# A change to a kernel

A Trainium2 kernel in raw Bass. Each change is traced through the code before it is run; then its result is given, and at the end why.

## The inputs

The reference program's inputs, by name, type and shape:

~~~text
x: float32 [2, 1024, 256]
ctx_1024: float32 [2, 77, 256]
mask_Bx1xS2_if1: int32 [2, 1, 77]
L0_attn_w_attn: float32 [256, 768]
L0_attn_b_attn: float32 [768]
L0_attn_w_proj: float32 [256, 256]
L0_attn_b_proj: float32 [256]
L0_xattn_Wq: float32 [256, 256]
L0_xattn_bq: float32 [256]
L0_xattn_Wk: float32 [256, 256]
L0_xattn_bk: float32 [256]
L0_xattn_Wv: float32 [256, 256]
L0_xattn_bv: float32 [256]
L0_xattn_Wo: float32 [256, 256]
L0_xattn_bo: float32 [256]
L0_ffn_centroids: float32 [8, 256]
L0_ffn_ln_g: float32 [8, 256]
L0_ffn_ln_b: float32 [8, 256]
L0_ffn_w1: float32 [8, 1024, 256]
L0_ffn_b1: float32 [8, 1024]
L0_ffn_w2: float32 [8, 256, 1024]
L0_ffn_b2: float32 [8, 256]
L1_attn_W_qkv: float32 [256, 3072]
L1_attn_b_qkv: float32 [3072]
L1_attn_W_out: float32 [1024, 256]
L1_attn_b_out: float32 [256]
L1_xattn_w_q: float32 [256, 256]
L1_xattn_b_q: float32 [256]
L1_xattn_w_k: float32 [256, 256]
L1_xattn_b_k: float32 [256]
L1_xattn_w_v: float32 [256, 256]
L1_xattn_b_v: float32 [256]
L1_xattn_w_o: float32 [256, 256]
L1_xattn_b_o: float32 [256]
L1_ffn_ln1_w: float32 [256]
L1_ffn_ln2_w: float32 [256]
L1_ffn_wq: float32 [256, 256]
L1_ffn_wk: float32 [256, 256]
L1_ffn_wv: float32 [256, 256]
L1_ffn_wo: float32 [256, 256]
L1_ffn_gate_w: float32 [8, 256]
L1_ffn_w1: float32 [8, 512, 256]
L1_ffn_w2: float32 [8, 256, 512]
L1_ffn_w3: float32 [8, 512, 256]
~~~

## The kernel

This version passes the check below. Parts that the changes do not touch are left out, as marked.

~~~python
import numpy as np
import concourse.bass as bass
from concourse import mybir
from contextlib import ExitStack
F32 = mybir.dt.float32
BF16 = mybir.dt.bfloat16
I32 = mybir.dt.int32
ALU = mybir.AluOpType
ACT = mybir.ActivationFunctionType
AX = mybir.AxisListType
B, S, D = 2, 1024, 256
T = B * S
P = 128
NT = T // P
KD = D // P
C = 256
NC = T // C
CT = C // P
SC = 77
HEADS = 16
E = 8
R = 256
NEG = -1.0e30
MASKED = -4.0e9
EPS = 1e-5
def two_halves(eng, n, step):
    step((0, 0, 0), None)
    step((1, 1, 0), (0, 0, 0))
    with eng.Fori(0, n // 2 - 1) as i:
        step((2 * i + 2, 0, i + 1), (2 * i + 1, 1, i))
        step((2 * i + 3, 1, i + 1), (2 * i + 2, 0, i + 1))
    step(None, (n - 1, 1, n // 2 - 1))
def in_stages(eng, n, step):
    step((0, 0, 0), None, None)
    step((1, 1, 0), (0, 0, 0), None)
    step((2, 0, 1), (1, 1, 0), (0, 0, 0))
    with eng.Fori(0, n // 2 - 2) as i:
        step((2 * i + 3, 1, i + 1), (2 * i + 2, 0, i + 1), (2 * i + 1, 1, i))
        step((2 * i + 4, 0, i + 2), (2 * i + 3, 1, i + 1), (2 * i + 2, 0, i + 1))
    step((n - 1, 1, n // 2 - 1), (n - 2, 0, n // 2 - 1), (n - 3, 1, n // 2 - 2))
    step(None, (n - 1, 1, n // 2 - 1), (n - 2, 0, n // 2 - 1))
    step(None, None, (n - 1, 1, n // 2 - 1))
def in_thirds(eng, n, step):
    assert (n - 2) % 3 == 0
    step((0, 0, 0), None)
    step((1, 1, 0), (0, 0, 0))
    with eng.Fori(0, (n - 2) // 3) as i:
        step((3 * i + 2, 2, i), (3 * i + 1, 1, i))
        step((3 * i + 3, 0, i + 1), (3 * i + 2, 2, i))
        step((3 * i + 4, 1, i + 1), (3 * i + 3, 0, i + 1))
    step(None, (n - 1, 1, (n - 2) // 3))
def wait(eng, sem, value):
    if not isinstance(value, int) or value > 0:
        eng.wait_ge(sem, value)
class Stage:
    def __init__(self, nc, name):
        self.nc, self.name, self.ctx, self.sems = nc, name, ExitStack(), []
    def __enter__(self):
        return self
    def __exit__(self, *_):
        if self.sems:
            self.nc.clear_and_free_semaphores(self.sems)
            self.nc.all_engine_barrier()
        self.ctx.close()
    def sb(self, name, shape, dt=F32):
        return self.ctx.enter_context(self.nc.sbuf_tensor(f"{self.name}_{name}", shape, dt))
    def ps(self, name, shape, dt=F32):
        return self.ctx.enter_context(self.nc.psum_tensor(f"{self.name}_{name}", shape, dt))
    def sem(self, name):
        self.sems.append(self.nc.alloc_semaphore(name=f"{self.name}_{name}"))
        return self.sems[-1]
    def block(self):
        return self.nc.Block()
def setup_stage(nc, G, x):
    with Stage(nc, "init") as st:
        filled, shaped, loaded, done = st.sem("filled"), st.sem("shaped"), st.sem("loaded"), st.sem("done")
        mS = st.sb("maskS", [P, P])
        mT = st.sb("maskT", [P, P])
        with st.block() as block:
            @block.sync
            def _(sp):
                sp.dma_start(G["X"][:], x.rearrange("(t p) d -> p t d", p=P)).then_inc(loaded, 16)
                sp.wait_ge(loaded, 16)
            @block.gpsimd
            def _(pool):
                for t in (G["ident"], mS, mT, G["sel16"], G["sel64"]):
                    pool.memset(t[:], 0.0).then_inc(filled, 1)
                pool.memset(G["eps"][:], EPS)
                pool.memset(G["lower"][:], 1.0).then_inc(filled, 1)
                pool.memset(G["ones"][:], 1.0)
                pool.wait_ge(filled, 6)
                def select(t, view, pattern, base, mult, op, fill):
                    pool.affine_select(out=view, in_=view, compare_op=op, fill=fill, base=base,
                                       pattern=pattern, channel_multiplier=mult).then_inc(shaped, 1)
                select(None, G["ident"][:], [[-1, P]], 0, 1, ALU.not_equal, 1.0)
                select(None, mS[:], [[-1, P]], 0, 1, ALU.is_ge, NEG)
                select(None, mT[:], [[1, P]], 0, -1, ALU.is_ge, NEG)
                select(None, G["sel16"][:].rearrange("p (a r) -> p a r", r=32), [[-32, 4], [0, 32]], -16, 1,
                       ALU.not_equal, 1.0)
                select(None, G["sel64"][:], [[0, 64]], -64, 1, ALU.not_equal, 1.0)
                select(None, G["lower"][:], [[1, P]], 0, -1, ALU.is_gt, 0.0)
            @block.vector
            def _(dve):
                dve.wait_ge(shaped, 6)
                dve.tensor_copy(G["identb"][:], G["ident"][:])
                dve.tensor_copy(G["maskS"][:], mS[:])
                dve.tensor_copy(G["maskT"][:], mT[:]).then_inc(done, 1)
def token_stage(nc, G, tag, *, norm, attn=None, resid=None, units=(), rope=False, wide=None,
                wf=None, bf=None, fscale=None, wv=None, bv=None, heads_group=4, hd=16, outs=None, gate=None,
                ln2=None):
    kf = attn[1].shape[0] // P if attn else 0
    narrow = attn is not None and len(attn[0].shape) == 4
    n_units = len(units)
    n_rot = n_units if rope else 0
    v_cols = wv.shape[1] if wv is not None else 0
    v_parts = max(1, v_cols // 512)
    n_rows_units = CT * v_parts if wv is not None else (CT if gate is not None else 0)
    NU = n_units + n_rot + n_rows_units
    SETS = [list(range(s, min(s + 4, n_units))) for s in range(0, n_units, 4)]
    NS = len(SETS)
    USET = len(SETS[0]) if SETS else 0
    RP = 4 if NU >= 4 else 2
    assert 2 * NU % RP == 0 and (NS <= 1 or NS % 2 == 0)
    passes = 1 if norm in ("ln", "rms") else 2
    dve_frees = [u >= n_units + n_rot or rope for u in range(NU)]
    with Stage(nc, tag) as st:
        if attn:
            ot = [st.sb(f"attnT{p}", [P, kf, C]) for p in range(2)]
            wo = st.sb("wo", [P, kf, D])
            bo = st.sb("bo", [P, CT, D])
        nf = wf.shape[1] if wf is not None else 0
        wfs = st.sb("wf", [P, KD, nf]) if nf else None
        bfs = st.sb("bf", [P, nf // P]) if bf is not None else None
        fsc = st.sb("fscale", [P, KD]) if fscale is not None else None
        wvs = st.sb("wv", [P, KD, v_cols]) if wv is not None else None
        bvs = st.sb("bv", [P, v_cols]) if bv is not None else None
        wg = st.sb("wg", [P, KD, E]) if gate is not None else None
        ln2s = st.sb("ln2", [P, CT, D]) if ln2 is not None else None
        if rope:
            cos = st.sb("cos", [P, T])
            sin = st.sb("sin", [P, T])
            t1 = st.sb("t1", [P, 4, C])
            t2 = st.sb("t2", [P, 4, C])
        xn = [st.sb(f"xn{p}", [P, CT, D]) for p in range(2)]
        xT = [st.sb(f"xT{p}", [P, KD, C]) for p in range(2)]
        stats = st.sb("stats", [P, CT, 6])
        mv = st.sb("mv", [P, CT, 2])
        ms = st.sb("ms", [P, CT, 2])
        sd = st.sb("sd", [P, CT, 1])
        rs = st.sb("rs", [P, CT, 1])
        if NS:
            fo = [st.sb(f"f{p}", [P, USET, C]) for p in range(2)]
        if NS and wide is None:
            rr = [st.sb(f"r{p}", [P, USET, C]) for p in range(2)]
            parts = [st.sb(f"parts{p}", [P, USET, 3, C], BF16) for p in range(2)]
        HPG = v_cols // hd if wv is not None else 0
        if HPG:
            vst = [st.sb(f"v{p}", [P, CT, HPG, hd + 1]) for p in range(2)]
        psY = [st.ps(f"psY{p}", [P, CT, D]) for p in range(2)]
        psX = [st.ps(f"psX{p}", [P, CT, KD, P]) for p in range(2)]
        psP = [st.ps(f"psP{p}", [P, 512]) for p in range(RP)]
        w_ld, o_ld = st.sem("weights_loaded"), [st.sem(f"attn_loaded{p}") for p in range(2)]
        y_ready, y_free = st.sem("y_ready"), st.sem("y_free")
        var_ready, sd_ready = st.sem("var_ready"), st.sem("sd_ready")
        xn_ready, turned, xT_ready = st.sem("xn_ready"), st.sem("turned"), st.sem("xT_ready")
        pu_ready, act_free, dve_free = st.sem("proj_ready"), st.sem("proj_free_act"), st.sem("proj_free_dve")
        parts_ready = st.sem("parts_ready")
        f_out = [st.sem(f"f_stored{p}") for p in range(2)]
        v_out = [st.sem(f"v_stored{p}") for p in range(2)]
        kept = st.sem("kept")
        loads = []
        if attn:
            loads += [(wo[:], attn[1].rearrange("(k p) n -> p k n", p=P))]
            if attn[2] is not None:
                loads += [(bo[:, t, :], attn[2].partition_broadcast(P)) for t in range(CT)]
        if nf:
            loads += [(wfs[:], wf.rearrange("(k p) n -> p k n", p=P))]
        if bf is not None:
            loads += [(bfs[:], bf)]
        if fscale is not None:
            loads += [(fsc[:], fscale)]
        if wv is not None:
# ... lines 183 to 192 left out
        def set_buffer(piece, s):
            c, p, r = piece
            return (p, r) if NS == 1 else (s % 2, c * (NS // 2) + s // 2)
# ... lines 196 to 235 left out
            def _(sp):
                for dst, src in loads:
                    sp.dma_start(dst, src).then_inc(w_ld, 16)
                def step(front, back):
                    if front and attn:
                        c, p, r = front
                        wait(sp, y_ready, c - 1)
                        if narrow:
                            view = attn[0].rearrange("(k e) o f t -> e k o f t", e=2)
                            for e in range(2):
                                sp.dma_start(ot[p][64 * e:64 * (e + 1), :, :],
                                             view[e, :, bass.ds(r, 1), :, C * p:C * (p + 1)].rearrange(
                                                 "k o f t -> f (k o) t")).then_inc(o_ld[p], 16)
                        else:
                            sp.dma_start(ot[p][:], attn[0][:, bass.ds(c * C, C)].rearrange("(k p) t -> p k t", p=P)
                                         ).then_inc(o_ld[p], 16)
                    if back and wide is not None:
                        store(sp, back)
                two_halves(sp, NC, step)
                if wide is not None:
                    all_stored(sp)
                sp.wait_ge(w_ld, n_loads)
            @block.gpsimd
            def _(pool):
                if outs is None and not NS or wide is not None:
                    return
                two_halves(pool, NC, lambda front, back: store(pool, back) if back else None)
                all_stored(pool)
# ... lines 264 to 326 left out
            def _(act):
                def step(front, back):
                    if front:
                        c, p, r = front
                        for q in range(passes):
                            act.wait_ge(var_ready, c * passes + q + 1)
                            src = mv[:, :, 1:2] if not (norm == "rms" or (norm == "ln_rms" and q)) else ms[:, :, 1:2]
                            act.activation(sd[:], src, ACT.Sqrt, bias=G["eps"][:]).then_inc(sd_ready, 1)
                    if back:
                        c, p, r = back
                        if isinstance(c, int) and c == 0:
                            act.wait_ge(w_ld, n_loads)
                        for s in range(NS):
                            b, uses = set_buffer(back, s)
                            us = SETS[s]
                            if not rope:
                                wait(act, f_out[b], uses * store_per_use)
                                for i, u in enumerate(us):
                                    act.wait_ge(pu_ready, c * NU + u + 1)
                                    slot = (p * NU + u) % RP
                                    bias = bfs[:, u:u + 1] if bf is not None else 0.0
                                    act.activation(fo[b][:, i, :], psP[slot][:, 0:C], ACT.Identity if bf is not None
                                                   else ACT.Copy, bias=bias).then_inc(act_free, 1)
                    if front:
                        c, p, r = front
                        act.wait_ge(turned, c + 1)
                        wait(act, pu_ready, (c - 1) * NU)
                        if fscale is None:
                            act.activation(xT[p][:].rearrange("p k (t q) -> p t k q", q=P), psX[p][:], ACT.Copy
                                           ).then_inc(xT_ready, 1)
                        else:
                            act.activation(xT[p][:, 0, :].rearrange("p (t q) -> p t q", q=P), psX[p][:, :, 0, :],
                                           ACT.Copy, scale=fsc[:, 0:1])
                            act.activation(xT[p][:, 1, :].rearrange("p (t q) -> p t q", q=P), psX[p][:, :, 1, :],
                                           ACT.Copy, scale=fsc[:, 1:2]).then_inc(xT_ready, 1)
                two_halves(act, NC, step)
# ... lines 363 to 482 left out
def context_stage(nc, G, tag, ctxT, wk, bk, wv, bv, mask, k_out, v_out, mask_out):
    W = B * SC
# ... lines 485 to 500 left out
            def _(sp):
                sp.dma_start(cT[:], ctxT.rearrange("(k p) t -> p k t", p=P)).then_inc(loaded, 16)
                sp.dma_start(wks[:], wk.rearrange("(k p) n -> p k n", p=P)).then_inc(loaded, 16)
                sp.dma_start(wvs[:], wv.rearrange("(k p) n -> p k n", p=P)).then_inc(loaded, 16)
                sp.dma_start(bks[:], bk).then_inc(loaded, 16)
                sp.dma_start(bvs[:], bv.partition_broadcast(SC)).then_inc(loaded, 16)
                if mask is not None:
                    sp.dma_start(mi[:], mask.rearrange("b a s -> (b a s)").partition_broadcast(P)).then_inc(loaded, 16)
                sp.wait_ge(done, 1)
                for hg in range(HEADS // 4):
                    at = hg % 2 * 64
                    for b in range(B):
                        sp.dma_start(k_out[:, hg, b].rearrange("i f s -> f i s"),
                                     parts[at:at + 64, hg // 2, :, b * SC:(b + 1) * SC]).then_inc(stored, 16)
                for b in range(B):
                    sp.dma_start(v_out[:, b].rearrange("g p x -> p g x"),
                                 v[:, b].rearrange("p (g h) x -> p g (h x)", h=4)).then_inc(stored, 16)
                if mask is not None:
                    for hg in range(HEADS // 4):
                        sp.dma_start(mask_out[hg * B:(hg + 1) * B].rearrange("(a b) h s -> a b h s", a=1), mb[:]
                                     ).then_inc(stored, 16)
                sp.wait_ge(stored, 16 * (HEADS // 4 * B + B + (HEADS // 4 if mask is not None else 0)))
            @block.tensor
            def _(pe):
                pe.wait_ge(loaded, 16 * (n - 1))
                for m in range(KD):
                    for k in range(KD):
                        pe.matmul(psK[m][:, 0:W], wks[:, k, m * P:(m + 1) * P], cT[:, k, :], start=(k == 0),
                                  stop=(k == KD - 1))
                for b in range(B):
                    for k in range(KD):
                        mm = pe.matmul(psV[b][0:SC, 0:D], cT[:, k, b * SC:(b + 1) * SC], wvs[:, k, :],
                                       start=(k == 0), stop=(k == KD - 1))
                mm.then_inc(ready, 1)
            @block.vector
            def _(dve):
                dve.memset(v[:, :, :, 16:17], 1.0)
                dve.wait_ge(loaded, 16 * (n - 1))
                if mask is not None:
                    dve.tensor_scalar(mf[:], mi[:], 0.0, None, ALU.not_equal)
                    dve.drain()
                    for b in range(B):
                        for h in range(4):
                            dve.tensor_scalar(mb[:, b, h, :], mf[0:1, b * SC:(b + 1) * SC], -MASKED, MASKED,
                                              ALU.mult, ALU.add)
                dve.wait_ge(ready, 1)
                for m in range(KD):
                    dve.tensor_scalar(f[:, m, :], psK[m][:, 0:W], bks[:, m:m + 1], None, ALU.add)
                    if mask is not None:
                        dve.drain()
                        dve.tensor_tensor(f[:, m, :], f[:, m, :], mf[:], ALU.mult)
                dve.drain()
                dve.tensor_copy(parts[:, :, 0, :], f[:])
                dve.drain()
                dve.tensor_tensor(r[:], f[:], parts[:, :, 0, :], ALU.subtract)
                dve.drain()
                dve.tensor_copy(parts[:, :, 1, :], r[:])
                dve.drain()
                dve.tensor_tensor(parts[:, :, 2, :], r[:], parts[:, :, 1, :], ALU.subtract)
                for b in range(B):
                    ins = dve.tensor_tensor(v[:, b, :, 0:16], psV[b][0:SC, 0:D].rearrange("p (h r) -> p h r", r=16),
                                            bvs[:].rearrange("p (h r) -> p h r", r=16), ALU.add)
                dve.drain()
                dve.memset(G["tick"][:], 0.0).then_inc(done, 1)
Q_PARTS = (0, 0, 1, 1, 0, 2)
K_PARTS = (0, 1, 0, 1, 2, 0)
def spread(costs_front, costs_back, first):
    work, total = np.cumsum(costs_back[first:]), sum(costs_front)
    done = np.cumsum(costs_front)
    return [0] * first + [int(np.searchsorted(done, w / work[-1] * total * (1 + 1e-9), side="right")) for w in work]
def attention_stage(nc, G, tag, *, q, k, v, o, causal=False, cross=False, mask=None, sums=None):
    H, hd = 4, 16
    n_groups = (HEADS // H) * B
    KT = [(0, SC)] if cross else [(i * P, P) for i in range(S // P)]
    NK = SC if cross else S
    QT = S // P
# ... lines 577 to 581 left out
    NS = len(units1)
    ugs = [(qh, i, max(0, k0 - 512 * qh) if causal else 0) for qh in range(2) for i, (k0, _) in enumerate(KT)
           if not causal or k0 < 512 * (qh + 1)]
    NUG, NST = len(ugs), len(ugs) * H
    HALF = [ug[0] for ug in ugs].index(1) * H
    RING = 3
    VC = H * (hd + 1)
    VT = 1 if cross else QT
    n_turns = 1 if cross else 2
    TR = H * QT // n_turns
    if not cross:
        due = spread([(t + 1) * P if causal else S for t, _ in units1],
                     [512 - ugs[u // H][2] for u in range(NST)], 0)
        INVERT_AT = NS // 2 if causal else NS // 4
    with Stage(nc, tag) as st:
# ... lines 597 to 625 left out
        stored = [st.sem(f"stored{p}") for p in range(3)]
        n_ld = 2 * len(Q_PARTS) + (mask is not None) + 1
        with st.block() as block:
            @block.sync
# ... lines 630 to 693 left out
            def _(pool):
                for p in (1, 2):
                    pool.memset(ks[p][base:K2], 1.0)
                    pool.drain()
                    if mask is not None:
                        pool.memset(qs[p][base:K2], 1.0)
                        pool.drain()
                if sums is not None:
                    pool.memset(rec[:], 0.0)
                    pool.drain()
                pool.memset(pool_tick[:], 0.0).then_inc(ones_set[1], 1)
                def step(front, back):
                    if back:
                        g, p, r = back
                        if sums is not None:
                            pool.wait_ge(inv_in, 16 * H * (g + 1))
                        else:
                            pool.wait_ge(rec_done, g + 1)
                        wait(pool, stored[p], r * H * 16)
                        pool.tensor_tensor(on[p][:], osb[p][:], rec[:], ALU.mult).then_inc(o_done, 1)
                        pool.wait_ge(o_done, g + 1)
                        for h in range(H):
                            pool.dma_start(o.rearrange("g o f t -> (g o) f t")[bass.ds(2 * g, 2), 16 * h:16 * h + 16]
                                           .rearrange("a f t -> f a t"),
                                           on[p][32 * h:32 * h + 16, :].rearrange("f (a t) -> f a t", a=2)
                                           ).then_inc(stored[p], 16)
                in_thirds(pool, n_groups, step)
                for p in range(3):
                    pool.wait_ge(stored[p], (n_groups - p + 2) // 3 * H * 16)
            @block.tensor
            def _(pe):
# ... lines 725 to 753 left out
                def rows_units(front, first, last):
                    for s in range(first, last):
                        rows_unit(front, s)
                        if n_turns == 2 and s == NS // 2:
                            turn_max(front, 0)
                def turn_max(front, w):
                    g = front[0]
                    pe.wait_ge(s_free, g * NS + (w + 1) * NS // n_turns)
                    part = (mx[:] if n_turns == 1 else mx[:, w:w + 1]).rearrange("p a h t -> p (a h t)")
                    pe.transpose(ps1[1][0:TR, 0:P], part, G["ident"][:]).then_inc(mt_ready, 1)
# ... lines 764 to 805 left out
                def step(front, back):
                    if front and (cross or not back):
                        pe.wait_ge(ld[front[1]], 16 * n_ld * (front[2] + 1))
                        rows_units(front, 0, NS)
                    if not back:
# ... lines 811 to 818 left out
                    for u in range(NST):
# ... lines 820 to 831 left out
                        if front and due[u] > s:
                            if s == 0:
                                pe.wait_ge(ld[front[1]], 16 * n_ld * (front[2] + 1))
                            rows_units(front, s, due[u])
                            s = due[u]
# ... lines 837 to 843 left out
            def _(act):
                def step(front, back):
                    if not back:
                        return
                    g, p, r = back
                    for u in range(NST):
                        ug, h = u // H, u % H
                        qh, i, c0 = ugs[ug]
                        rows = KT[i][1]
                        act.wait_ge(st_ready, g * NST + u + 1)
                        if h == 0 and ug >= RING:
                            act.wait_ge(pv_done, g * NUG + ug - RING + 1)
                        act.activation(pr[ug % RING][0:rows, h, c0:512], ps2[u % 2][0:rows, 0:512 - c0], ACT.Exp,
                                       scale=scale).then_inc(ex_done, 1)
                    act.wait_ge(pv_done, (g + 1) * NUG)
                    wait(act, o_done, g - 1)
                    act.activation(osb[p][:], psO[:], ACT.Copy).then_inc(o_copied, 1)
                in_thirds(act, n_groups, step)
# ... lines 862 to 921 left out
def wide_attention_stage(nc, G, tag, *, q, k, v, o):
    hd = 64
    n_groups = HEADS * B
    QT = S // P
    scale = float(hd) ** -0.5
    NS = QT
    NST = 2 * QT
    RING = 8
    NADD = NST - 2
    added_at = lambda u: u + 1 if u < 2 else u - 1
    FIRST_ROWS, LAST_ROWS = 5, 13
    due = [min(NS, max(0, -(-NS * (u + 1 - FIRST_ROWS) // (LAST_ROWS - FIRST_ROWS)))) for u in range(NST)]
    TURN = LAST_ROWS + 1
    with Stage(nc, tag) as st:
# ... lines 936 to 959 left out
        stored = [st.sem(f"stored{p}") for p in range(2)]
        n_ld = 2
        with st.block() as block:
            @block.sync
            def _(sp):
                sp.wait_ge(ones_set, 1)
                def step(front, back):
                    if front:
                        g, p, r = front
                        feats, cols = bass.ds(r * 64, 64), slice(p * S, (p + 1) * S)
                        wait(sp, st_ready, (g - 1) * NST)
                        sp.dma_start(kf[p][0:64, :], k[feats, cols]).then_inc(ld[p], 16)
                        sp.dma_start(qf[p][0:64, :], q[feats, cols]).then_inc(ld[p], 16)
                        wait(sp, pv_done, (g - 1) * QT)
                        sp.dma_start(vs[p][:].rearrange("p t x -> p (t x)"),
                                     v[bass.ds(r, 1), :, p * QT:(p + 1) * QT, :].rearrange("g p t x -> p (g t x)")
                                     ).then_inc(vld[p], 16)
                        sp.wait_ge(neg_ready, g + 1)
                        sp.dma_start(qf[p][64:65, :].rearrange("p (t q) -> p t q", q=P),
                                     neg[p][:]).then_inc(mld[p], 16)
                two_halves(sp, n_groups, step)
            @block.gpsimd
            def _(pool):
                def step(front, back):
                    if back:
                        g, p, r = back
                        for u in range(2, NST):
                            i, h = u // 2, u % 2
                            if i == 1:
                                wait(pool, lb_ready, g)
                            elif h == 0:
                                pool.drain()
                            pool.wait_ge(ex_done, g * NST + u + 1)
                            pool.tensor_tensor(sums[h][:], pr[h][:] if i == 1 else sums[h][:], pr[u % RING][:],
                                               ALU.add).then_inc(added, 1)
                            if u == NST // 2 and (not isinstance(g, int) or g > 0):
                                store(g - 1, 1 - p, r if p else r - 1)
                        if not front:
                            store(g, p, r)
                def store(g, p, r):
                    pool.wait_ge(o_done, g + 1)
                    for h in range(2):
                        pool.dma_start(o[bass.ds(r * 64, 64), p * S + 512 * h:p * S + 512 * (h + 1)],
                                       on[p][64 * h:64 * (h + 1), :]).then_inc(stored[p], 16)
                two_halves(pool, n_groups, step)
                for p in range(2):
                    pool.wait_ge(stored[p], n_groups // 2 * 2 * 16)
            @block.tensor
            def _(pe):
                pe.wait_ge(ones_set, 1)
                def rows_unit(front, s):
                    g, p, r = front
                    if s == 0:
                        pe.wait_ge(cast, g + 1)
                    if s >= 2:
                        pe.wait_ge(s_free, g * NS + s - 1)
                    elif s == 1:
                        wait(pe, neg_ready, g)
                    else:
                        wait(pe, s_free, g * NS - 1)
                    for a in range(0, S, 512):
                        mm = pe.matmul(ps1[s % 2][:, a:a + 512], qs[:, s * P:(s + 1) * P], ks[:, a:a + 512],
                                       start=True, stop=True)
                    mm.then_inc(s_ready, 1)
                def turn_max(front):
                    pe.wait_ge(s_free, (front[0] + 1) * NS)
                    pe.transpose(ps1[1][0:QT, 0:P], mx[:], G["ident"][:]).then_inc(mt_ready, 1)
                def cols_unit(back, u):
                    g, p, r = back
                    i, h = u // 2, u % 2
                    if u >= 2:
                        pe.wait_ge(ex_done, g * NST + u - 1)
                    pe.matmul(ps2[u % 2][:], kf[p][:, i * P:(i + 1) * P], qf[p][:, 512 * h:512 * (h + 1)],
                              start=True, stop=True).then_inc(st_ready, 1)
                def values_unit(back, i):
                    g, p, r = back
                    pe.wait_ge(ex_done, g * NST + 2 * i + 2)
                    if i == 0:
                        pe.wait_ge(vld[p], 16 * (r + 1))
                        wait(pe, o_copied, g)
                    for h in range(2):
                        mm = pe.matmul(psO[64 * h:64 * (h + 1), :], vs[p][:, i, 0:hd], pr[(2 * i + h) % RING][:],
                                       start=(i == 0), stop=(i == QT - 1))
                    mm.then_inc(pv_done, 1)
                def spread_sums(g):
                    pe.wait_ge(added, (g + 1) * NADD)
                    wait(pe, rec_done, g)
                    for h in range(2):
                        mm = pe.matmul(psL[64 * h:64 * (h + 1), :], G["ones"][:, 0:64], sums[h][:],
                                       start=True, stop=True)
                    mm.then_inc(lb_ready, 1)
                def step(front, back):
                    if not back:
                        for s in range(NS):
                            rows_unit(front, s)
                        turn_max(front)
                        return
                    g, p, r = back
                    later = not isinstance(g, int) or g > 0
                    s = 0
                    pe.wait_ge(mld[p], 16 * (r + 1))
                    for u in range(NST):
                        cols_unit(back, u)
                        if u == 1 and later:
                            spread_sums(g - 1)
                        if u % 2 and u >= 3:
                            values_unit(back, u // 2 - 1)
                        if front:
                            for s in range(s, due[u]):
                                rows_unit(front, s)
                            s = due[u]
                            if u == TURN:
                                turn_max(front)
                    values_unit(back, QT - 1)
                    if not front:
                        spread_sums(g)
                two_halves(pe, n_groups, step)
            @block.scalar
            def _(act):
                def step(front, back):
                    if not back:
                        return
                    g, p, r = back
                    for u in range(NST):
                        act.wait_ge(st_ready, g * NST + u + 1)
                        if u >= RING:
                            act.wait_ge(pv_done, g * QT + (u - RING) // 2 + 1)
                            act.wait_ge(added, g * NADD + added_at(u - RING))
                        elif not isinstance(g, int) or g > 0:
                            last = max(w for w in range(NST) if w % RING == u)
                            act.wait_ge(pv_done, g * QT - QT + last // 2 + 1)
                            act.wait_ge(added, g * NADD - NADD + added_at(last))
                        act.activation(pr[u % RING][:], ps2[u % 2][:], ACT.Exp, scale=scale).then_inc(ex_done, 1)
                    act.wait_ge(pv_done, (g + 1) * QT)
                    wait(act, o_done, g)
                    act.activation(osb[:], psO[:], ACT.Copy).then_inc(o_copied, 1)
                two_halves(act, n_groups, step)
            @block.vector
            def _(dve):
                for p in range(2):
                    dve.memset(kf[p][64:65, :], 1.0)
                dve.drain()
                dve.memset(G["tick"][:], 0.0).then_inc(ones_set, 1)
                def normalize(g, p, r):
                    dve.wait_ge(lb_ready, g + 1)
                    dve.reciprocal(rec[:], psL[:]).then_inc(rec_done, 1)
                    dve.drain()
                    wait(dve, stored[p], r * 2 * 16)
                    dve.wait_ge(o_copied, g + 1)
                    dve.tensor_tensor(on[p][:], osb[:], rec[:], ALU.mult).then_inc(o_done, 1)
                def step(front, back):
                    if front:
                        g, p, r = front
                        if back and (not isinstance(g, int) or g > 1):
                            normalize(g - 2, p, r - 1)
                        dve.wait_ge(ld[p], 16 * n_ld * (r + 1))
                        wait(dve, s_ready, g * NS)
                        dve.tensor_copy(qs[:], qf[p][0:hd, :])
                        dve.tensor_copy(ks[:], kf[p][0:hd, :]).then_inc(cast, 1)
                        for s in range(NS):
                            dve.wait_ge(s_ready, g * NS + s + 1)
                            dve.tensor_reduce(mx[:, s:s + 1], ps1[s % 2][:], AX.X, ALU.max).then_inc(s_free, 1)
                        wait(dve, mld[p], 16 * r)
                        dve.wait_ge(mt_ready, g + 1)
                        dve.tensor_scalar(neg[p][:], ps1[1][0:QT, 0:P], -1.0, None, ALU.mult).then_inc(neg_ready, 1)
                    elif back:
                        g, p, r = back
                        normalize(g - 1, 1 - p, r)
                        normalize(g, p, r)
                two_halves(dve, n_groups, step)
def n_pieces(K):
    n = K * T // R + E - 1
    return n + n % 2
def route_stage(nc, G, tag, K, rows, sorted_rows, table, place, weight):
    NJ = n_pieces(K)
    KN = K * NT
    with Stage(nc, tag) as st:
        lg = G["logits"]
        iota_i, iota = st.sb("iota_i", [P, NT, E], I32), st.sb("iota", [P, NT, E])
        start_i, starts = st.sb("start_i", [P, NJ], I32), st.sb("starts", [P, NJ])
        top = st.sb("top", [P, K, NT])
        eq, cand, l2 = st.sb("eq", [P, NT, E]), st.sb("cand", [P, NT, E]), st.sb("l2", [P, NT, E])
        first = st.sb("first", [P, NT])
        oh = st.sb("onehot", [P, KN, E])
        tot = [st.sb(f"tot{i}", [P, KN, E]) for i in range(2)]
        count, count_i = st.sb("count", [P, E]), st.sb("count_i", [P, E], I32)
        basee = st.sb("base", [P, E])
        pos = st.sb("pos", [P, KN, E])
        posr = st.sb("posr", [P, KN])
        ex, owner = st.sb("ex", [P, NT]), st.sb("owner", [P, NJ])
        ge = st.sb("ge", [P, NJ])
        zero = st.sb("zero", [P, 2, D])
        psB, psT_ = st.ps("before", [P, KN * E]), st.ps("totals", [P, KN * E])
        iotas, oh_ready, counted = st.sem("iotas"), st.sem("oh_ready"), st.sem("counted")
        exp_in, exp_out = st.sem("exp_in"), st.sem("exp_out")
        zeroed, cleared, placed, sent = st.sem("zeroed"), st.sem("cleared"), st.sem("placed"), st.sem("sent")
        with st.block() as block:
            @block.gpsimd
            def _(pool):
                pool.iota(iota_i[:], pattern=[[0, NT], [1, E]], base=0, channel_multiplier=0)
                pool.iota(start_i[:], pattern=[[R, NJ]], base=0, channel_multiplier=0).then_inc(iotas, 1)
                pool.wait_ge(placed, 1)
                pool.wait_ge(cleared, NJ * 16)
                for k in range(K):
                    for t in range(NT):
                        pool.indirect_dma_start(
                            sorted_rows, bass.IndirectOffsetOnAxis(ap=place[:, k * NT + t:k * NT + t + 1], axis=0),
                            rows[:, t, :], None).then_inc(sent, 16)
                pool.wait_ge(sent, K * NT * 16)
            @block.sync
            def _(sp):
                sp.wait_ge(zeroed, 1)
                for j in range(NJ):
                    sp.dma_start(sorted_rows[j * R:(j + 1) * R, :].rearrange("(t p) d -> p t d", p=P), zero[:]
                                 ).then_inc(cleared, 16)
                sp.wait_ge(cleared, NJ * 16)
            @block.tensor
            def _(pe):
                pe.wait_ge(oh_ready, 1)
                flat = oh[:].rearrange("p s e -> p (s e)")
                pe.matmul(psB[:], G["lower"][:], flat, start=True, stop=True)
                pe.matmul(psT_[:], G["ones"][:], flat, start=True, stop=True).then_inc(counted, 1)
            @block.scalar
            def _(act):
                act.wait_ge(exp_in, 1)
                act.activation(ex[:], first[:], ACT.Exp).then_inc(exp_out, 1)
            @block.vector
            def _(dve):
                def op(ins):
                    dve.drain()
                op(dve.memset(zero[:], 0.0))
                dve.memset(G["tick"][:], 0.0).then_inc(zeroed, 1)
                dve.wait_ge(iotas, 1)
                op(dve.tensor_copy(iota[:], iota_i[:]))
                op(dve.tensor_copy(starts[:], start_i[:]))
                op(dve.tensor_copy(l2[:], lg[:]))
                for k in range(K):
                    sel = oh[:, k * NT:(k + 1) * NT, :]
                    op(dve.tensor_reduce(top[:, k, :], l2[:], AX.X, ALU.max))
                    op(dve.tensor_tensor(eq[:], l2[:], top[:, k, :].unsqueeze(2).broadcast_to([P, NT, E]), ALU.is_equal))
                    op(dve.tensor_scalar(cand[:], iota[:], -float(E), None, ALU.add))
                    op(dve.tensor_tensor(cand[:], cand[:], eq[:], ALU.mult))
                    op(dve.tensor_reduce(first[:], cand[:], AX.X, ALU.min))
                    op(dve.tensor_scalar(first[:], first[:], float(E), None, ALU.add))
                    op(dve.tensor_tensor(sel, iota[:], first[:].unsqueeze(2).broadcast_to([P, NT, E]), ALU.is_equal))
                    if k + 1 < K:
                        op(dve.scalar_tensor_tensor(l2[:].rearrange("p t e -> p (t e)"), sel.rearrange("p t e -> p (t e)"),
                                                    NEG, l2[:].rearrange("p t e -> p (t e)"), ALU.mult, ALU.add))
                dve.memset(G["tick"][:], 0.0).then_inc(oh_ready, 1)
                if K == 1:
                    op(dve.tensor_scalar(first[:], top[:, 0, :], -1.0, None, ALU.mult))
                else:
                    op(dve.tensor_tensor(first[:], top[:, 1, :], top[:, 0, :], ALU.subtract))
                dve.memset(G["tick"][:], 0.0).then_inc(exp_in, 1)
                dve.wait_ge(counted, 1)
                op(dve.tensor_copy(tot[0][:].rearrange("p s e -> p (s e)"), psT_[:]))
                a, d = 0, 1
                while d < KN:
                    dve.tensor_copy(tot[1 - a][:, 0:d, :], tot[a][:, 0:d, :])
                    op(dve.tensor_tensor(tot[1 - a][:, d:, :], tot[a][:, d:, :], tot[a][:, 0:KN - d, :], ALU.add))
                    a, d = 1 - a, 2 * d
                op(dve.tensor_scalar(count_i[:], tot[a][:, KN - 1, :], float(R - 1), None, ALU.add))
                shift = R.bit_length() - 1
                op(dve.tensor_scalar(count_i[:], count_i[:], shift, shift, ALU.logical_shift_right,
                                     ALU.logical_shift_left))
                op(dve.tensor_copy(count[:], count_i[:]))
                op(dve.memset(basee[:], 0.0))
                for e in range(1, E):
                    op(dve.tensor_tensor(basee[:, e:e + 1], basee[:, e - 1:e], count[:, e - 1:e], ALU.add))
                op(dve.tensor_tensor(pos[:], psB[:].rearrange("p (s e) -> p s e", e=E),
                                     basee[:].unsqueeze(1).broadcast_to([P, KN, E]), ALU.add))
                op(dve.tensor_tensor(pos[:, 1:, :], pos[:, 1:, :], tot[a][:, 0:KN - 1, :], ALU.add))
                op(dve.tensor_tensor(pos[:], pos[:], oh[:], ALU.mult))
                op(dve.tensor_reduce(posr[:], pos[:], AX.X, ALU.add))
                op(dve.tensor_copy(place[:], posr[:]))
                dve.memset(G["tick"][:], 0.0).then_inc(placed, 1)
                op(dve.memset(owner[:], 0.0))
                for e in range(1, E):
                    op(dve.tensor_scalar(ge[:], starts[:], basee[:, e:e + 1], None, ALU.is_ge))
                    op(dve.tensor_tensor(owner[:], owner[:], ge[:], ALU.add))
                op(dve.tensor_copy(table[:], owner[0:1, :]))
                dve.wait_ge(exp_out, 1)
                op(dve.tensor_scalar(first[:], ex[:], 1.0, None, ALU.add))
                op(dve.reciprocal(weight[:, 0, :], first[:]))
                if K == 2:
                    op(dve.tensor_tensor(weight[:, 1, :], ex[:], weight[:, 0, :], ALU.mult))
def expert_stage(nc, G, tag, K, sorted_rows, results, table, *, F, w1, w2, w3=None, b1=None, b2=None, g=None, b=None):
    NJ = n_pieces(K)
    NF = F // P
    RT = R // P
    UP = NF * (2 if w3 is not None else 1)
    affine = g is not None
    with Stage(nc, tag) as st:
        xg = [st.sb(f"xg{p}", [P, RT, D]) for p in range(2)]
        xT = [st.sb(f"xT{p}", [P, KD, R]) for p in range(2)]
        w1s = [st.sb(f"w1_{p}", [P, KD, F]) for p in range(2)]
        w3s = [st.sb(f"w3_{p}", [P, KD, F]) for p in range(2)] if w3 is not None else None
        w2s = [st.sb(f"w2_{p}", [P, NF, D]) for p in range(2)]
        if affine:
            gb = [st.sb(f"gb{p}", [P, 2, KD]) for p in range(2)]
            b1s = [st.sb(f"b1_{p}", [P, NF]) for p in range(2)]
            b2s = [st.sb(f"b2_{p}", [P, RT, D]) for p in range(2)]
        gate = st.sb("gated", [P, 2, R])
        h = [st.sb(f"h{p}", [P, NF, R]) for p in range(2)]
        yo = [st.sb(f"y{p}", [P, RT, D]) for p in range(2)]
        psX = [st.ps(f"psX{p}", [P, RT, KD, P]) for p in range(2)]
        psU = [st.ps(f"psU{i}", [P, 512]) for i in range(4)]
        psD = [st.ps(f"psD{p}", [P, RT, D]) for p in range(2)]
        ld = [st.sem(f"loaded{p}") for p in range(2)]
        turned, xT_ready = st.sem("turned"), st.sem("xT_ready")
        u_ready, u_free, gated = st.sem("up_ready"), st.sem("up_free"), st.sem("gate_ready")
        d_ready, y_ready = st.sem("down_ready"), st.sem("y_ready")
        stored = [st.sem(f"stored{p}") for p in range(2)]
        n_ld = 16 * (4 if not affine else 8)
        with st.block() as block:
            @block.sync
            def _(sp):
                def step(front, back):
                    if front:
                        j, p, r = front
                        e = sp.value_load(table[0:1, bass.ds(j, 1)], min_val=0, max_val=E - 1)
                        wait(sp, d_ready, j - 1)
                        sp.dma_start(xg[p][:], sorted_rows[bass.ds(j * R, R), :].rearrange("(t p) d -> p t d", p=P)
                                     ).then_inc(ld[p], 16)
                        pairs = [(w1s[p], w1)] + ([(w3s[p], w3)] if w3 is not None else []) + [(w2s[p], w2)]
                        for dst, src in pairs:
                            sp.dma_start(dst[:], src[bass.ds(e, 1), :, :].rearrange("e (k p) n -> p (e k) n", p=P)
                                         ).then_inc(ld[p], 16)
                        if affine:
                            for i, src in enumerate((g, b)):
                                sp.dma_start(gb[p][:, i, :], src[bass.ds(e, 1), :, :].rearrange("e p k -> p (e k)")
                                             ).then_inc(ld[p], 16)
                            sp.dma_start(b1s[p][:], b1[bass.ds(e, 1), :, :].rearrange("e p k -> p (e k)")
                                         ).then_inc(ld[p], 16)
                            for t in range(RT):
                                sp.dma_start(b2s[p][:, t, :], b2[bass.ds(e, 1), :].broadcast_to([P, D])
                                             ).then_inc(ld[p], 16)
                    if back:
                        j, p, r = back
                        sp.wait_ge(y_ready, j + 1)
                        sp.dma_start(results[bass.ds(j * R, R), :].rearrange("(t p) d -> p t d", p=P), yo[p][:]
                                     ).then_inc(stored[p], 16)
                two_halves(sp, NJ, step)
                for p in range(2):
                    sp.wait_ge(stored[p], NJ // 2 * 16)
            @block.tensor
            def _(pe):
                def step(front, back):
                    if back:
                        j, p, r = back
                        pe.wait_ge(xT_ready, j + 1)
                        for n in range(UP):
                            if not (isinstance(j, int) and j == 0 and n < 4):
                                pe.wait_ge(u_free, j * UP + n - 3)
                            ws = w1s if w3 is None or n % 2 == 0 else w3s
                            m = n if w3 is None else n // 2
                            for k in range(KD):
                                mm = pe.matmul(psU[n % 4][:, 0:R], ws[p][:, k, m * P:(m + 1) * P], xT[p][:, k, :],
                                               start=(k == 0), stop=(k == KD - 1))
                            mm.then_inc(u_ready, 1)
                        pe.wait_ge(u_free, (j + 1) * UP)
                        wait(pe, y_ready, j - 1)
                        for t in range(RT):
                            for m in range(NF):
                                mm = pe.matmul(psD[p][:, t, :], h[p][:, m, t * P:(t + 1) * P], w2s[p][:, m, :],
                                               start=(m == 0), stop=(m == NF - 1))
                        mm.then_inc(d_ready, 1)
                    if front:
                        j, p, r = front
                        pe.wait_ge(ld[p], n_ld * (r + 1))
                        wait(pe, xT_ready, j - 1)
                        for t in range(RT):
                            for k in range(KD):
                                mm = pe.transpose(psX[p][:, t, k, :], xg[p][:, t, k * P:(k + 1) * P], G["ident"][:])
                        mm.then_inc(turned, 1)
                two_halves(pe, NJ, step)
            @block.scalar
            def _(act):
                def step(front, back):
                    if back:
                        j, p, r = back
                        for m in range(NF if w3 is not None else 0):
                            act.wait_ge(u_ready, j * UP + 2 * m + 1)
                            if m >= 2:
                                act.wait_ge(u_free, j * UP + 2 * (m - 1))
                            act.activation(gate[:, m % 2, :], psU[2 * m % 4][:, 0:R], ACT.Silu).then_inc(gated, 1)
                    if front:
                        j, p, r = front
                        act.wait_ge(turned, j + 1)
                        wait(act, d_ready, j - 1)
                        for k in range(KD):
                            dst = xT[p][:, k, :].rearrange("p (t q) -> p t q", q=P)
                            if affine:
                                ins = act.activation(dst, psX[p][:, :, k, :], ACT.Identity, scale=gb[p][:, 0, k:k + 1],
                                                     bias=gb[p][:, 1, k:k + 1])
                            else:
                                ins = act.activation(dst, psX[p][:, :, k, :], ACT.Copy)
                        ins.then_inc(xT_ready, 1)
                two_halves(act, NJ, step)
            @block.vector
            def _(dve):
                def step(front, back):
                    if not back:
                        return
                    j, p, r = back
                    if w3 is None:
                        for n in range(UP):
                            dve.wait_ge(u_ready, j * UP + n + 1)
                            dve.tensor_scalar(h[p][:, n, :], psU[n % 4][:, 0:R], b1s[p][:, n:n + 1], 0.0, ALU.add,
                                              ALU.max).then_inc(u_free, 1)
                    else:
                        for m in range(NF):
                            dve.wait_ge(gated, j * NF + m + 1)
                            dve.wait_ge(u_ready, j * UP + 2 * m + 2)
                            dve.tensor_tensor(h[p][:, m, :], psU[(2 * m + 1) % 4][:, 0:R], gate[:, m % 2, :],
                                              ALU.mult).then_inc(u_free, 2)
                    dve.wait_ge(d_ready, j + 1)
                    wait(dve, stored[p], 16 * r)
                    if affine:
                        dve.tensor_tensor(yo[p][:], psD[p][:], b2s[p][:], ALU.add).then_inc(y_ready, 1)
                    else:
                        dve.tensor_copy(yo[p][:], psD[p][:]).then_inc(y_ready, 1)
                two_halves(dve, NJ, step)
def combine_stage(nc, G, tag, K, results, place, weight, add, out=None):
    with Stage(nc, tag) as st:
        got = st.sb("got", [P, K * NT, D])
        fetched, ready, stored = st.sem("fetched"), st.sem("ready"), st.sem("stored")
        X = G["X"]
        with st.block() as block:
            @block.gpsimd
            def _(pool):
                for t in range(NT):
                    for k in range(K):
                        pool.indirect_dma_start(
                            got[:, t * K + k, :], None, results,
                            bass.IndirectOffsetOnAxis(ap=place[:, k * NT + t:k * NT + t + 1], axis=0)
                        ).then_inc(fetched, 16)
            @block.vector
            def _(dve):
                dve.tensor_tensor(X[:], X[:], add[:], ALU.add)
                dve.drain()
                dve.wait_ge(fetched, 16 * K * NT)
                for k in range(K):
                    for t in range(NT):
                        ins = dve.scalar_tensor_tensor(X[:, t, :], got[:, t * K + k, :], weight[:, k, t:t + 1],
                                                       X[:, t, :], ALU.mult, ALU.add)
                        if k == K - 1:
                            ins.then_inc(ready, 1)
                    dve.drain()
            @block.sync
            def _(sp):
                if out is not None:
                    for t in range(NT):
                        sp.wait_ge(ready, t + 1)
                        sp.dma_start(out[t * P:(t + 1) * P, :], X[:, t, :]).then_inc(stored, 16)
                    sp.wait_ge(stored, 16 * NT)
def decoder(nc, A, out):
    G = {"cos": A["cos"], "sin": A["sin"]}
    Q16 = nc.dram_tensor("q16_scratch", (3, HEADS // 4, 2 * B, 64, 512), BF16, kind="Internal").ap()
    K16 = nc.dram_tensor("k16_scratch", (3, HEADS // 4, 2 * B, 64, 512), BF16, kind="Internal").ap()
    V16 = nc.dram_tensor("v16_scratch", (HEADS // 4, 2 * B, P, 4, 4 * 17), F32, kind="Internal").ap()
    QKW = nc.dram_tensor("qk_wide_scratch", (2048, T), F32, kind="Internal").ap()
    VW = nc.dram_tensor("vw_scratch", (HEADS, P, NT, 65), F32, kind="Internal").ap()
    CK = [nc.dram_tensor(f"ctx_k_scratch{i}", (3, HEADS // 4, B, 64, SC), BF16, kind="Internal").ap() for i in range(2)]
    CV = [nc.dram_tensor(f"ctx_v_scratch{i}", (HEADS // 4, B, SC, 4 * 17), F32, kind="Internal").ap() for i in range(2)]
    CM = nc.dram_tensor("mask_scratch", (HEADS // 4 * B, 4, SC), BF16, kind="Internal").ap()
    OA = nc.dram_tensor("attn_scratch", (HEADS // 4, 2 * B, 64, 512), F32, kind="Internal").ap()
    SU = nc.dram_tensor("sums_scratch", (2, 3, 4 * S), F32, kind="Internal").ap()
    OW = nc.dram_tensor("attn_wide_scratch", (1024, T), F32, kind="Internal").ap()
    SR = nc.dram_tensor("sorted_scratch", (n_pieces(2) * R, D), F32, kind="Internal").ap()
    RE = nc.dram_tensor("results_scratch", (n_pieces(2) * R, D), F32, kind="Internal").ap()
    def units(*scratches):
        return [[scr[:, 2 * m + e] for e in range(2)] for scr in scratches for m in range(2)]
    a16 = dict(q=Q16, k=K16, v=V16, o=OA, sums=SU)
# ... lines 1434 to 1471 left out
def layout(inputs):
# ... lines 1473 to 1483 left out
    table = lambda t: c(np.tile(t.T.astype(np.float32), (P // hd, B)))
# ... lines 1485 to 1516 left out
def kernel(**inputs):
# ... lines 1518 to 1521 left out
    for name, a in layout(inputs).items():
        arrays[f"in_{name}"] = a
        args[name] = nc.dram_tensor(f"in_{name}", a.shape, mybir.dt.from_np(a.dtype), kind="ExternalInput").ap()
    out = nc.dram_tensor("out", (T, D), F32, kind="ExternalOutput").ap()
# ... lines 1526 to 1529 left out
~~~

## The check

Each version is built for the chip and then run in the instruction-level simulator with its race detector on. The run must end, and the outputs must be finite and agree with the reference within bounds. A version can fail by a data race, a semaphore race, a deadlock, NaN or inf, wrong values, a read of memory that it has not written, or a refusal by the build. The simulator fills memory that was never written with NaN and refuses most reads of bytes that still belong to an earlier tile.

## Change 1, to the kernel above

~~~diff
--- before.py
+++ after.py
@@ -19,7 +19,7 @@
 SC = 77
 HEADS = 16
 E = 8
-R = 256
+R = 128
 NEG = -1.0e30
 MASKED = -4.0e9
 EPS = 1e-5
@@ -1133,6 +1133,7 @@
 def route_stage(nc, G, tag, K, rows, sorted_rows, table, place, weight):
     NJ = n_pieces(K)
     KN = K * NT
+    NCLEAR = NJ * R // (2 * P)
     with Stage(nc, tag) as st:
         lg = G["logits"]
         iota_i, iota = st.sb("iota_i", [P, NT, E], I32), st.sb("iota", [P, NT, E])
@@ -1159,7 +1160,7 @@
                 pool.iota(iota_i[:], pattern=[[0, NT], [1, E]], base=0, channel_multiplier=0)
                 pool.iota(start_i[:], pattern=[[R, NJ]], base=0, channel_multiplier=0).then_inc(iotas, 1)
                 pool.wait_ge(placed, 1)
-                pool.wait_ge(cleared, NJ * 16)
+                pool.wait_ge(cleared, NCLEAR * 16)
                 for k in range(K):
                     for t in range(NT):
                         pool.indirect_dma_start(
@@ -1169,10 +1170,10 @@
             @block.sync
             def _(sp):
                 sp.wait_ge(zeroed, 1)
-                for j in range(NJ):
-                    sp.dma_start(sorted_rows[j * R:(j + 1) * R, :].rearrange("(t p) d -> p t d", p=P), zero[:]
+                for j in range(NCLEAR):
+                    sp.dma_start(sorted_rows[2 * P * j:2 * P * (j + 1), :].rearrange("(t p) d -> p t d", p=P), zero[:]
                                  ).then_inc(cleared, 16)
-                sp.wait_ge(cleared, NJ * 16)
+                sp.wait_ge(cleared, NCLEAR * 16)
             @block.tensor
             def _(pe):
                 pe.wait_ge(oh_ready, 1)
@@ -1270,7 +1271,7 @@
         u_ready, u_free, gated = st.sem("up_ready"), st.sem("up_free"), st.sem("gate_ready")
         d_ready, y_ready = st.sem("down_ready"), st.sem("y_ready")
         stored = [st.sem(f"stored{p}") for p in range(2)]
-        n_ld = 16 * (4 if not affine else 8)
+        n_ld = 16 * (4 if not affine else 6 + RT)
         with st.block() as block:
             @block.sync
             def _(sp):
~~~

### Trace

1. The diff, hunk by hunk.
   - `R = 128`: alters `n_pieces`, the starts iota, the round-up to `R - 1`, `shift`, the row counts of `SR` and `RE`, and `RT`, `xg`, `xT`, `gate`, `h`, `yo`, `b2s`, `psX`, `psD` and the `psU` slices.
   - `NCLEAR = NJ * R // (2 * P)`: a new Python count.
   - The pool wait on `cleared` becomes `NCLEAR * 16`.
   - The sync clear loop makes `NCLEAR` trips of `2 * P` rows, and its final wait changes to match.
   - `n_ld` in the affine case becomes `16 * (6 + RT)`.

2. Piece counts. For K=2, `n = 4096 // 128 + 7 = 39`, padded to 40. For K=1, `n = 2048 // 128 + 7 = 23`, padded to 24. The old values were 24 and 16. Both new values are even, so `two_halves` runs `Fori(0, 19)` or `Fori(0, 11)`. With NJ=40 the loop's last trip i=18 gives fronts 38 and 39, then the tail takes back piece 39 with p=1, r=19. Each parity gets 20 stores, matching `NJ // 2 * 16 = 320`.

3. Is every sorted row cleared? `zero` is `[P, 2, D]`, so one DMA covers 256 rows. For K=2, NCLEAR = 40*128//256 = 20: trip 0 clears rows 0..255, trip 10 clears 2560..2815, trip 19 clears 4864..5119. The expert reads up to 40*128 = 5120. For K=1, NCLEAR = 12 clears 3072 rows, and 24*128 = 3072. Even NJ leaves no remainder. `SR` holds `n_pieces(2) * R = 5120` rows, so both fit.

4. Can the scatter overtake a clear? `cleared` receives 20 increments of 16, 320 in all, and the pool waits for `NCLEAR * 16 = 320`. That is the full total of all clears, so no partial count from several DMAs in flight can satisfy it early. The Trainium skill's DMA page says only the full increment means that the data has landed. For K=1 the figures are 12 and 192. The source `zero` is memset, then drained, then `tick` increments `zeroed`. Closed.

5. Routing arithmetic. The iota has step 128 and 40 entries, ending at 4992. `shift = 128.bit_length() - 1 = 7`, while the added constant is 127. A count of 0 gives 0; 1 gives 128>>7<<7 = 128; 128 gives 255>>7<<7 = 128; 129 gives 256. The values stay far below 2^24, so fp32 is exact.

6. Can a place pass the end? The padded counts are multiples of 128 summing to at most 4096 + 8*127 = 5112, hence at most 39*128 = 4992. The last place is at most 4991, inside 5120. For K=1 the bound is 2048+1016 = 3064, rounded down to 2944, inside 3072. Trailing pieces get owner 7 from `starts >= base`, and work on cleared zeros. Each real segment starts at a multiple of 128, so no piece straddles two experts.

7. Does `table` hold 40 entries? `tensor_copy(table[:], owner[0:1, :])` needs shape `[1, NJ]`. Its allocation lies in the partly omitted `decoder`. NJ was already different for K=1 and K=2 (16 and 24), which fits a size derived from K, but nothing printed settles it. The uses of `place` and `weight` involve K and NT, not R.

8. Load counts. Affine, without w3: xg 1, w1 and w2 2, gb 2, b1 1, b2 `RT` = 1, seven in all. `n_ld = 16 * (6 + 1) = 112`, where the old value was 16*8 with RT=2. Non-affine, with w3: xg, w1, w3 and w2 make four, unchanged at 64. At piece 0 the PE waits 112; at piece 2, 224. Could the next round on the same parity leak into this wait? Sync issues piece j only after `d_ready >= j - 1`, so piece j-2 has already been consumed. No early satisfaction.

9. Shapes at RT=1. `xT[p][:, k, :].rearrange("p (t q) -> p t q", q=P)` gives `[P, 1, 128]`, and `psX[p][:, :, k, :]` is `[P, 1, 128]`. `h[p][:, m, 0:128]` is a legal 128-column stationary operand. `yo`, `psD` and `b2s` are all `[P, 1, 256]`. `results[ds(j*128, 128)]` matches `[P, 1, D]`. SBUF use shrinks by half in the piece buffers; the growth in `starts`, `owner` and `ge` is 16 floats each.

10. PSUM placement is the quiet change. `psX0`, `psX1`, `psD0` and `psD1` were 2 KiB each, one bank apiece; they are now 1 KiB each. Whether raw `psum_tensor` rounds to a bank is not shown. If packed tightly, psX0 and psX1 share a bank, psU0..3 take four whole banks, and psD0 and psD1 share another. Every matmul output still lies within one bank. Suspicion: does a PE write to one half collide with a read of the other?

11. The psX pair. For front j the PE first runs back j-1, which begins `pe.wait_ge(xT_ready, j)`. This says that ACT has finished reading piece j-1's `psX`, so transposes of j start afterwards. Trip j=1: wait 1. Trip j=20: wait 20. Last j=39: wait 39. ACT then reads piece j only after `turned >= j + 1`, and the PE touches the pair again only after `xT_ready >= j + 1`. The pair is never written and read together.

12. The psD pair. The printed wait `y_ready >= j - 1` covers only piece j-2, so sharing would need more. Before the down matmuls of j, the PE also waits `u_free >= (j + 1) * UP`. All `u_free` increments come from DVE operations on piece j's `h`, which DVE issues after its read of `psD` for j-1. The Trainium skill's PSUM page calls VectorE's queue strict FIFO, and one engine works the operations in turn with a pipeline flush between them. So the last `u_free` of j follows the end of the read of j-1. The DVE read of j waits `d_ready >= j + 1`, and the next psD write is again behind `u_free` of j+1. The shared bank would stay ordered.

13. Written bits. Each psD piece is now one group: `start` at m=0, accumulation through NF-1. No other group is open in that bank meanwhile, since PE order finishes piece j before j+1. The transposes here do not accumulate. A bank-wide clear harms no partial sum.

14. Neighbouring hazards. `h[p]` for j is written after DVE passed `d_ready >= j`, hence after the PE read j-2. `yo[p]` is overwritten after `stored[p] >= 16 * r`. `xT[p]` waits `d_ready >= j - 1`. None depends on the piece size. `psU[n % 4][:, 0:R]` keeps its own four whole banks and the same counters.

15. Forecast. The clears, load counts, rounding and bounds all agree with R=128. The riskiest new access is the possible sharing of one bank by psD0 and psD1, closed by `pe.wait_ge(u_free, (j + 1) * UP)`. What remains is the unseen size of `table`, and any use of `R` in omitted lines. A pass is expected.

Verdict before the run: it passes the check (chance of passing: 88 in 100).

### Result

The version passed the check.

## Why change 1 passed

A near version deadlocked:

~~~text
DeadlockException: Deadlock detected!
simulate(): machine quiescent with 53 timeline(s) still parked — deadlock:
  core 0 I-7827: parked on SemWait { wait: SyncWait { sync_type: semaphore, id: 108, ant_name: Some("e2_y_ready"), wait_mode: sem_ge_imm, wait_value: Some(1), wait_reg: None }, receive_overhead_ns: 0 }
  core 0 I-7938: parked on SemWait { wait: SyncWait { sync_type: semaphore, id: 100, ant_name: Some("e2_loaded0"), wait_mode: sem_ge_imm, wait_value: Some(128), wait_reg: None }, receive_overhead_ns: 29 }
[cut]
~~~

From that version to this one:

~~~diff
--- before.py
+++ after.py
@@ -1272,5 +1272,5 @@
         d_ready, y_ready = st.sem("down_ready"), st.sem("y_ready")
         stored = [st.sem(f"stored{p}") for p in range(2)]
-        n_ld = 16 * (4 if not affine else 8)
+        n_ld = 16 * (4 if not affine else 6 + RT)
         with st.block() as block:
             @block.sync
~~~

The easiest place to break was the load count of the affine expert stage. `n_ld` must equal what sync adds to `ld[p]` per piece. One `b2` load is issued per `t in range(RT)`, and `RT = R // P` falls from 2 to 1.

The loads are `xg`, `w1`, `w2`, two `gb`, one `b1` and one `b2`: seven, or 112. The line `n_ld = 16 * (4 if not affine else 6 + RT)` gives 112. The non-affine case has four loads, none depending on RT.

The near version kept `8`, so PE waited for 128, as I-7938 shows on `e2_loaded0`. Only 112 could arrive. The next loads on that semaphore belong to piece 2, and sync issues them only after its back step for piece 0 passes `sp.wait_ge(y_ready, j + 1)`. I-7827 is parked there with value 1. That `y_ready` needs PE's work on piece 0, so the circle closes. The message does not name the engines; the two waits match these lines.

The deciding rule comes from the code: the wait must equal the increments issued. The Trainium skill's DMA page supplies the 16 per DMA and the need for the full count.

The clears also hold: 20 or 12 DMAs of 256 rows cover exactly 5120 or 3072 rows.

On a chip. No chip run of this version is shown, and a pass in the simulator leaves that open.

The trace in hindsight. The forecast was right. Step 8 decided it: seven affine loads, `16 * (6 + 1) = 112`, against the old 128. Step 9 is false for K=1: "16 floats each" should be 8, since NJ goes from 16 to 24; 16 holds for K=2, from 24 to 40. Step 12 leans on "a pipeline flush between them"; the Trainium skill's VectorE page says that an operation that is not held starts earlier, so the argument there rests on the queue's order and the completion increments. Step 10 leaves the PSUM packing open, and steps 11 to 13 argue that even tight packing would be safe; the pass does not show which packing was used. Step 7 left the size of `table` open in omitted lines; the pass settles that the build and simulator accept it.

To carry over. When a constant that sets the trip count of a load loop changes, recount the DMAs issued per round on each semaphore, for every variant of the stage, and compare with the waited total. A hard-coded total that fitted the old trip count can leave the consumer waiting for loads that are never issued.
